# A change to a kernel

A Trainium2 kernel in raw Bass. Each change is traced through the code before it is run; then its result is given, and at the end why.

## The inputs

From the reference program:

~~~python
kernel_name = 'mk_xattn_ffn_d2_seqx_r4_cd0e2e'
~~~

The reference program's inputs, by name, type and shape:

~~~text
x: float32 [16, 256, 256]
itok_S_0_31: int32 [256]
ctx_1024: float32 [16, 256, 256]
mask_1x1xSxS2_fk1: float32 [1, 1, 256, 256]
L0_ffn_w_red: float32 [256, 16]
L0_ffn_wg: float32 [8, 16]
L0_ffn_W1: float32 [8, 256, 512]
L0_ffn_b1: float32 [8, 512]
L0_ffn_W2: float32 [8, 512, 256]
L0_ffn_b2: float32 [8, 256]
L1_xattn_Wq: float32 [256, 256]
L1_xattn_bq: float32 [256]
L1_xattn_Wk: float32 [256, 256]
L1_xattn_bk: float32 [256]
L1_xattn_Wv: float32 [256, 256]
L1_xattn_bv: float32 [256]
L1_xattn_Wo: float32 [256, 256]
L1_xattn_bo: float32 [256]
L1_ffn_gate_w: float32 [1024, 256]
L1_ffn_up_w: float32 [1024, 256]
L1_ffn_down_w: float32 [256, 1024]
L1_ffn_s_in: float32 [1]
L1_ffn_s_in_down: float32 [1]
~~~

## The kernel

This version passes the check below. Parts that the changes do not touch are left out, as marked.

~~~python
from contextlib import ExitStack
import numpy as np
import concourse.bass as bass
from concourse import mybir
ALU = mybir.AluOpType
ACT = mybir.ActivationFunctionType
AX = mybir.AxisListType
F32 = mybir.dt.float32
BF16 = mybir.dt.bfloat16
I32 = mybir.dt.int32
I16 = mybir.dt.int16
U32 = mybir.dt.uint32
P = 128
EPS = 1e-5
# ... lines 15 to 18 left out
class Steps:
    def __init__(self, eng, sem):
        self.eng, self.sem, self.n, self.i, self.per, self.start = eng, sem, 0, None, 0, 0
    def enter(self, i, per):
        self.i, self.per, self.start = i, per, self.n
    def leave(self, times):
        assert self.n - self.start == self.per, (self.n - self.start, self.per)
        self.n = self.start + self.per * times
        self.i = None
    def put(self, ins):
        ins.then_inc(self.sem, 1)
        self.n += 1
        return self.n
    def need(self, n=None):
        n = self.n if n is None else n
        self.eng.wait_ge(self.sem, n if self.i is None else self.i * self.per + n)
# ... lines 35 to 41 stand in the diff
    DC = D // P
    E1 = NB
    E2 = W1.shape[1]
    H2 = W1.shape[3]
    HC2 = H2 // P
    NTILE = NT // P
    GR = wgT.shape[0]
    JS = P // NB
    JU = JS // 2
    PU = P // 2
    NCH = -(-((S + E1 * (JU - 1)) // JU) // 2)
    NCH = -(-NCH // 8) * 8
    NG = NCH // 4
    NIX = NCH + 8
    ROWW = D + E2 + 4
    C_LG, C_MR, C_ID = D, D + E2, D + E2 + 2
    R2 = NT + P
# ... lines 59 to 62 left out
    HD = D // NH
# ... lines 64 to 70 left out
    XB = NB + 1
    rows_d = nc.dram_tensor("rows_by_expert", (E2 * R2 + P, ROWW), F32).ap()
    x2_d = nc.dram_tensor("x_after_ffn", (NT, D), F32).ap()
    es = ExitStack()
    with es:
        def sb(name, shape, dt=F32, stack=es):
            return stack.enter_context(nc.sbuf_tensor(name, shape, dt))
        def sem(name):
# ... lines 79 to 85 stand in the diff
        before = sb("before", [P, P])
        iota_c = sb("iota_c", [P, P])
        iota_r = sb("iota_r", [P, 1])
        iota_ri = sb("iota_ri", [P, 1], I32)
        onesb = sb("onesb", [P, P], BF16)
        beforeb = sb("beforeb", [P, P], BF16)
        jslot = sb("jslot", [P, JS, NB])
        region = sb("region", [P, E2])
# ... lines 94 to 100 stand in the diff
        WoS = sb("WoS", [P, DC, D])
# ... lines 102 to 112 left out
        ea = ExitStack()
        W1s = sb("W1s", [P, E2, DC, H2], F32, ea)
# ... lines 115 to 123 left out
        chkb = sb("chkb", [E1, P], F32, ea)
# ... lines 125 to 129 left out
        sp1 = sb("sp1", [P, 2], F32, ea)
        lmat = sb("lmat", [P, 2, P], F32, ea)
        rmat = sb("rmat", [P, 2, NIX], F32, ea)
        pm16i = sb("pm16i", [P, 1], I32, ea)
        pmS = sb("pmS", [P, 1], F32, ea)
        valid = sb("valid", [P, NIX], F32, ea)
        inv = sb("inv", [P, NIX], F32, ea)
        idxf = sb("idxf", [P, NIX], F32, ea)
        idxu = sb("idxu", [P, NIX], U32, ea)
        nid1 = sb("nid1", [P, NIX], F32, ea)
        ecmp = W2s[0:1, E2 - 2:E2].rearrange("p e c d -> p (e c d)")[:, 0:2 * NIX * E1].rearrange("p (n e) -> p n e", e=E1)
        ecf = sb("ecf", [1, 2 * NIX], F32, ea)
        eci = sb("eci", [1, 2 * NIX], I32, ea)
        wredT_s = sb("wredT_s", [GR, D], F32, ea)
# ... lines 144 to 158 stand in the diff
        amf = sb("amf", [P, 4], F32, ea)
        oh = sb("oh", [P, 4, E2], F32, ea)
        cnt = sb("cnt", [P, E2], F32, ea)
        pq = sb("pq", [P, 4, E2], F32, ea)
        pf = sb("pf", [P, 4], F32, ea)
        pi = sb("pi", [P, 2, 4], U32, ea)
        zi = sb("zi", [1, E2], I32, ea)
        nck = sb("nck", [P, 4, E2], F32, ea)
        ncki = sb("ncki", [P, E2], I32, ea)
        bcmp = sb("bcmp", [1, 2, NSX, E2], F32, ea)
        bt = sb("bt", [1, 4, NSX], F32, ea)
# ... lines 170 to 177 stand in the diff
        num = sb("num", [P, 4, E2], F32, ea)
# ... lines 179 to 203 left out
        cb = sb("cb", [P, DC, S], F32, eg)
# ... lines 205 to 236 left out
        ec.close()
# ... lines 238 to 254 stand in the diff
        s_cb, s_cxn, s_ct, s_cxt, s_ck, s_cke, s_cq, s_cqe, s_cv, s_cve = [
            sem(n) for n in ("s_cb", "s_cxn", "s_ct", "s_cxt", "s_ck", "s_cke", "s_cq", "s_cqe", "s_cv", "s_cve")]
        s_S, s_sub, s_exp, s_pT, s_pTe, s_pv, s_cn, s_cT, s_cTe, s_wo, s_fin = [
            sem(n) for n in ("s_S", "s_sub", "s_exp", "s_pT", "s_pTe", "s_pv", "s_cn", "s_cT", "s_cTe", "s_wo", "s_fin")]
        s_add = sem("s_add")
        s_cdone = sem("s_cdone")
        s_ctx, s_bnd, s_bndA, s_flag, s_vg, s_vn = [sem(n) for n in ("s_ctx", "s_bnd", "s_bndA", "s_flag", "s_vg", "s_vn")]
        n_cb, n_xn, n_ct, n_xt, n_kv, n_kb, n_q, n_qe = [sem(n) for n in ("n_cb", "n_xn", "n_ct", "n_xt", "n_kv", "n_kb", "n_q", "n_qe")]
        n_S, n_add, n_sub, n_exp, n_pT, n_pTe, n_pv = [sem(n) for n in ("n_S", "n_add", "n_sub", "n_exp", "n_pT", "n_pTe", "n_pv")]
        n_cn, n_cT, n_cTe, n_wo, n_fin = [sem(n) for n in ("n_cn", "n_cT", "n_cTe", "n_wo", "n_fin")]
# ... lines 265 to 269 left out
        s_out = sem2("s_out")
        N_CONST = 12
        block = es.enter_context(nc.Block())
        @block.sync
        def _(sp):
            def load_expert(e):
                sp.dma_start(W1s[:, bass.ds(e, 1)], W1[:, bass.ds(e, 1)]).then_inc(s_w, 16)
                sp.dma_start(W2s[:, bass.ds(e, 1)], W2[:, bass.ds(e, 1)]).then_inc(s_w, 16)
            sp.dma_start(itoki[:], itok).then_inc(s_itok, 16)
# ... lines 279 to 289 stand in the diff
            sp.dma_start(WkS[:], WkT).then_inc(s_cw, 16)
# ... lines 291 to 293 left out
            sp.dma_start(bkS[:], bk).then_inc(s_cw, 16)
# ... lines 295 to 316 stand in the diff
                    r = sp.value_load(b_row[0:1, bass.ds(g * 4 + u, 1)], min_val=0, max_val=E2 * R2)
                    sp.dma_start(row[h][:, u, :], rows_d[bass.ds(r, P), :]).then_inc(s_ld[h], 16)
# ... lines 319 to 336 left out
            with sp.Fori(0, NTILE // 4) as i:
                for k in range(2):
                    sp.wait_ge(s_y, i * 4 + (2 * k + 2))
                    sp.dma_start(out[bass.ds(i * 4 * P + 2 * k * P, 2 * P), :].rearrange("(t p) d -> p t d", p=P),
                                 yo[:, k]).then_inc(s_out[k], 16)
            for k in range(2):
                sp.wait_ge(s_out[k], 16 * (NTILE // 4) + 16)
# ... lines 344 to 407 stand in the diff
                        pool.wait_ge(s_x2, i * 8 + (h * 4 + u + 1))
                        pool.sem_inc(s_idle, 1)
                        pool.indirect_dma_start(x2_d, bass.IndirectOffsetOnAxis(ap=niU[:, h, u:u + 1], axis=0),
                                                row[h][:, u, 0:D], None, bounds_check=NT - 1,
                                                oob_is_err=False).then_inc(s_sc2[h], 16)
            pool.wait_ge(s_bnd, 1)
            pool.partition_all_reduce(boundA[:], bound[:], P, bass.bass_isa.ReduceOp.max).then_inc(s_bndA, 1)
# ... lines 415 to 421 left out
            with pool.If(narrow == 1):
# ... lines 423 to 425 left out
                def context(bt, h):
                    pool.tensor_copy(nCB[h][:], ctxs[:, bass.ds(bt, 1), :, S - KW:S].rearrange("p o c s -> p (o c) s")
                                     .unsqueeze(2).broadcast_to([P, DC, 2, KW])).then_inc(n_cb, 1)
# ... lines 429 to 433 left out
                pool.wait_ge(n_kv, NB + 2)
            with pool.Else():
# ... lines 436 to 442 stand in the diff
            pool.drain().then_inc(s_cdone, 1)
# ... lines 444 to 456 left out
        @block.scalar
        def _(act):
            act.wait_ge(s_const, N_CONST)
# ... lines 460 to 489 stand in the diff
                act.dma_start(rows_d[bass.ds(r, P), :], zeros[:]).then_inc(s_zd, 16)
            act.activation(tscr[:], tscr[:], ACT.Gelu)
            def scores_rows(g, h):
                act.wait_ge(s_dl, g + 1)
                act.activation(th[:], dl[:], ACT.Tanh, scale=0.5).then_inc(s_th, 1)
                for p in range(2):
                    act.wait_ge(s_tb, g * 2 + (p + 1))
                    act.copy(xt[h][:, 2 * p:2 * p + 2].rearrange("p u c t -> p (u c t)"), bank[p][:]).then_inc(s_xtb, 1)
# ... lines 498 to 618 left out
            with act.Fori(0, NTILE // 4) as i:
                def hidden_out(u):
                    act.wait_ge(s_hT, i * 4 + (u + 1))
                    act.copy(hqT[:, u % 2].rearrange("p c t -> p (c t)"), bank[6][:].bitcast(BF16)).then_inc(s_hTe, 1)
# ... lines 623 to 626 left out
                for u in range(4):
# ... lines 628 to 684 stand in the diff
                    for v in range(u + 1):
                        pe.matmul(bank[7][:, u * E2:(u + 1) * E2], (beforeb if v == u else onesb)[:], ohb[:, v, :],
                                  start=v == 0, stop=v == u)
# ... lines 688 to 706 stand in the diff
                pe.wait_ge(s_xb, g * 4 + 4)
                for p in range(2):
# ... lines 709 to 715 stand in the diff
                for h in range(2):
# ... lines 717 to 719 left out
                    def up(u):
                        ex = expert(u)
# ... lines 722 to 734 left out
                    def down(u):
                        ex = expert(u)
# ... lines 737 to 990 left out
        def _(v):
            st = Steps(v, s_v)
            tt, ts, red = v.tensor_tensor, v.tensor_scalar, v.tensor_reduce
            def bc(ap, n):
# ... lines 995 to 1021 stand in the diff
            st.link(tt(posq[:], posq[:], ohs[:], ALU.mult))
            st.link(red(pos1[:], posq[:], AX.X, ALU.add))
# ... lines 1024 to 1027 left out
            for c in range(2):
                ts(lmat[:, c, :], jslot[:].rearrange("p j b -> p (j b)"), pos1f[:, 2 + c:3 + c], sp1[:, c:c + 1],
# ... lines 1030 to 1070 stand in the diff
                st.link(ins)
                v.sem_inc(s_idle, 1)
                for u in range(4):
                    ins = v.max_index(i8[:, u, :], m8[:, u, :], R[:, u, C_LG:C_LG + E2])
# ... lines 1075 to 1127 stand in the diff
            st.link(ts(ncki[:], ncki[:], P.bit_length() - 1, None, ALU.logical_shift_right))
# ... lines 1129 to 1142 left out
            st.link(ts(b_exp[:], bt[:, 0], float(E2 - 1), None, ALU.min))
            ts(b_row[:], bt[:, 3], float(E2 * R2), None, ALU.min).then_inc(s_btab, 1)
            v.wait_ge(s_btab, 1)
# ... lines 1146 to 1152 stand in the diff
            red(bound[:, 5:6], maskS[:], AX.XY, ALU.max, apply_absolute_value=True)
            red(mrow[:, 0, :], maskS[:, :, 0:S - KW], AX.X, ALU.max)
            st.link(red(mrow[:, 1, :], maskS[:, :, S - KW:S], AX.X, ALU.max))
            st.link(tt(mrow[:, 2, :], mrow[:, 0, :], mrow[:, 1, :], ALU.subtract))
            red(bound[:, 6:7], mrow[:, 2, :], AX.X, ALU.max).then_inc(s_bnd, 1)
            v.wait_ge(s_w, 16 * (2 * E2 + 2))
            def prepare(g, h, idx):
                R = row[h]
                v.wait_ge(s_ld[h], idx * 64 + 64)
# ... lines 1162 to 1168 stand in the diff
                v.tensor_copy(niU[:, h, :], niF[:, 1, :])
# ... lines 1170 to 1176 left out
                v.sem_inc(s_idle, 1)
            prepare(0, 0, 0)
            with v.Fori(0, NG2 // 2) as i:
                st.enter(i, 2 * 8)
                for h in range(2):
# ... lines 1182 to 1184 left out
                    def hidden(u):
                        ex = expert(u)
# ... lines 1187 to 1447 left out
            def group(g, last_results):
                rows_norm(g + 1)
                v.wait_ge(s_h, g * 4 + 4)
                scales([rows4, pair(0), pair(1)])
                rows_values()
                if last_results:
                    results(g - 1)
                values(*((hq[p][:], pair(p)[0], wraw[:, p, :], 2, NB2, 4 * NBX + 2 * NB2 * p, s_hu, s_hq) for p in range(2)))
# ... lines 1456 to 1467 left out
def kernel(x, itok_S_0_31, ctx_1024, mask_1x1xSxS2_fk1, L0_ffn_w_red, L0_ffn_wg, L0_ffn_W1, L0_ffn_b1, L0_ffn_W2,
# ... lines 1469 to 1473 left out
    A = np.asarray
    B, S, D = x.shape
    NH, HD = 16, D // 16
# ... lines 1477 to 1483 left out
    bv[:, 0:HD] = A(L1_xattn_bv).reshape(NH, HD)
    FF = L1_ffn_gate_w.shape[0]
    arrays = {
# ... lines 1487 to 1492 stand in the diff
        "W1": c(A(L0_ffn_W1).reshape(8, D // P, P, -1).transpose(2, 0, 1, 3)),
        "b1": c(A(L0_ffn_b1)),
        "W2": c(A(L0_ffn_W2).reshape(8, -1, P, D).transpose(2, 0, 1, 3)),
# ... lines 1496 to 1517 left out
~~~

## The check

Each version is built for the chip and then run in the instruction-level simulator with its race detector on. The run must end, and the outputs must be finite and agree with the reference within bounds. A version can fail by a data race, a semaphore race, a deadlock, NaN or inf, wrong values, a read of memory that it has not written, or a refusal by the build. The simulator fills memory that was never written with NaN and refuses most reads of bytes that still belong to an earlier tile.

## Change 1, to the kernel above

~~~diff
--- before.py
+++ after.py
@@ -35,7 +35,7 @@
     def link(self, ins):
         self.put(ins)
         self.need()
-def two_layers_kernel(nc, x, itok, ctxT, mask, w_redT, wgT, W1, b1, W2, b2,
+def two_layers_kernel(nc, x, itok, ctxT, ctxO, mask, w_redT, wgT, W1, b1, W2, b2,
                       WqT, bq, WkT, bk, WvT, bv, WoT, bo, gate_w, up_w, down_w, s_in, s_in_down, out):
     NT, D = x.shape
     NB, S = ctxT.shape[1], ctxT.shape[3]
@@ -79,7 +79,10 @@
             return es.enter_context(nc.semaphore(name))
         def sem2(name):
             return [sem(f"{name}{h}") for h in range(2)]
-        bank = [es.enter_context(nc.psum_tensor(f"bank{i}", [P, 512], F32)) for i in range(8)]
+        bank = [es.enter_context(nc.psum_tensor(f"bank{i}", [P, 512], F32)) for i in range(2)]
+        quad = es.enter_context(nc.psum_tensor("quad", [P, 4, 512], F32))
+        bank += [quad[:, i] for i in range(4)]
+        bank += [es.enter_context(nc.psum_tensor(f"bank{i}", [P, 512], F32)) for i in range(6, 8)]
         ident = sb("ident", [P, P])
         identb = sb("identb", [P, P], BF16)
         ones = sb("ones", [P, P])
@@ -94,7 +97,8 @@
         zeros = sb("zeros", [P, ROWW])
         epsc = sb("epsc", [P, 1])
         tscr = sb("tscr", [P, 1])
-        ctxs = sb("ctxs", [P, XB, DC, S])
+        CW = S + 2 * E2
+        ctxs = sb("ctxs", [P, XB, DC, CW])
         WqS = sb("WqS", [P, DC, D])
         WkS = sb("WkS", [P, DC, D])
         WvS = sb("WvS", [P, DC, NH * VW])
@@ -144,15 +148,18 @@
         wgT_s = sb("wgT_s", [GR, E2], F32, ea)
         wg2 = sb("wg2", [GR, E2], F32, ea)
         rnorm = sb("rnorm", [P, 2, E2], F32, ea)
-        gw = sb("gw", [P, DC, E2], F32, ea)
-        ic = sb("ic", [P, 2, 4], U32, ea)
-        xg = [sb(f"xg{h}", [P, 4, D], F32, ea) for h in range(2)]
-        row = [sb(f"row{h}", [P, 4, ROWW], F32, ea) for h in range(2)]
-        xn = [sb(f"xn{k}", [P, 4, D], F32, ea) for k in range(2)]
-        xt = [sb(f"xt{k}", [P, 4, DC, P], F32, ea) for k in range(2)]
+        wmean = sb("wmean", [GR, 2], F32, ea)
+        gwp = sb("gwp", [P, DC, 32], F32, ea)
+        xg = [sb(f"xg{h}", [P, 4, D], F32, ea) for h in range(3)]
+        row = [sb(f"row{h}", [P, 4, ROWW], F32, ea) for h in range(3)]
+        xn0 = sb("xn0", [P, 4, D], F32, ea)
+        xts = sb("xts", [P, 2, 4, DC, P], F32, ea)
+        xt = [xts[:, k] for k in range(2)]
         bst = sb("bst", [P, 2, 4, 6], F32, ea)
-        mv = sb("mv", [P, 4, 2], F32, ea)
-        rs = sb("rs", [P, 4], F32, ea)
+        mv = sb("mv", [P, 2, 4, 2], F32, ea)
+        rs = sb("rs", [P, 2, 4], F32, ea)
+        nmr = sb("nmr", [P, 2, 4], F32, ea)
+        lgt = sb("lgt", [P, 4, E2], F32, ea)
         ohb = sb("ohb", [P, 4, E2], BF16, ea)
         m8 = sb("m8", [P, 4, 8], F32, ea)
         i8 = sb("i8", [P, 4, 8], U32, ea)
@@ -170,8 +177,11 @@
         b_row = sb("b_row", [1, NSX], I32, ea)
         b_exp = sb("b_exp", [1, NSX], I32, ea)
         hid = sb("hid", [P, 4, H2], F32, ea)
-        xz = hid[:].rearrange("p u h -> p (u h)").rearrange("p (u z c t) -> p u z c t", u=4, z=2, c=DC)
+        xz = [hid[:].rearrange("p u h -> p (u h)").rearrange("p (u z c t) -> p u z c t", u=4, z=2, c=DC),
+              xts[:].rearrange("p k u c t -> p (k u c t)").rearrange("p (u z c t) -> p u z c t", u=4, z=2, c=DC)]
+        ctxN = W1s[:].rearrange("p e c h -> p (e c h)").rearrange("p (e c d) -> p e c d", e=NB, c=DC)
         hidT = sb("hidT", [P, 2, HC2, P], F32, ea)
+        gexT = hidT[:].rearrange("p k c t -> p k (c t)")
         lmx = sb("lmx", [P, 4], F32, ea)
         dl = sb("dl", [P, 4, E2], F32, ea)
         th = sb("th", [P, 4, E2], F32, ea)
@@ -238,17 +248,20 @@
         s_const, s_itok, s_w, s_gatew, s_zero0 = sem("s_const"), sem("s_itok"), sem("s_w"), sem("s_gatew"), sem("s_zero0")
         s_v, s_p = sem("s_v"), sem("s_p")
         s_pe0, s_dv0, s_sq0 = sem("s_pe0"), sem("s_dv0"), sem("s_sq0")
-        s_tab, s_ic = sem("s_tab"), sem("s_ic")
-        s_gath, s_scat = sem2("s_gath"), sem2("s_scat")
-        s_st, s_sd, s_xn, s_t, s_xt = sem2("s_st"), sem2("s_sd"), sem2("s_xn"), sem2("s_t"), sem2("s_xt")
-        s_mm, s_x1, s_lg, s_oh, s_rk, s_pos = sem("s_mm"), sem("s_x1"), sem("s_lg"), sem("s_oh"), sem("s_rk"), sem("s_pos")
+        s_tab = sem("s_tab")
+        s_gath, s_scat = [[sem(f"{n}{k}") for k in range(3)] for n in ("s_gath", "s_scat")]
+        s_st, s_sd = sem2("s_st"), sem2("s_sd")
+        s_nmr, s_xn, s_t, s_xt = sem("s_nmr"), sem("s_xn"), sem("s_t"), sem("s_xt")
+        s_ctn, s_cen, s_gw, s_gwc, s_ge1, s_get, s_ge2, s_gex, s_eci = [
+            sem(n) for n in ("s_ctn", "s_cen", "s_gw", "s_gwc", "s_ge1", "s_get", "s_ge2", "s_gex", "s_eci")]
+        s_mm, s_x1, s_oh, s_rk, s_pos = sem("s_mm"), sem("s_x1"), sem("s_oh"), sem("s_rk"), sem("s_pos")
         s_ziv, s_zd, s_btab = sem("s_ziv"), sem("s_zd"), sem("s_btab")
         s_ld, s_sc2 = sem2("s_ld"), sem2("s_sc2")
         s_dl, s_th, s_xb, s_tb, s_xtb = sem("s_dl"), sem("s_th"), sem("s_xb"), sem("s_tb"), sem("s_xtb")
         s_h1, s_hb, s_ge, s_ht, s_hte, s_o, s_ot, s_x2 = (sem("s_h1"), sem("s_hb"), sem("s_ge"), sem("s_ht"), sem("s_hte"),
                                                           sem("s_o"), sem("s_ot"), sem("s_x2"))
         s_bdone = sem("s_bdone")
-        s_free, s_idle = sem("s_free"), sem("s_idle")
+        s_idle = sem("s_idle")
         s_cw, s_kbz = sem("s_cw"), sem("s_kbz")
         s_cx = [sem(f"s_cx{k}") for k in range(NTILE // 4)]
         s_cst, s_csd = sem("s_cst"), sem("s_csd")
@@ -279,11 +292,13 @@
             sp.dma_start(wredT_s[:], w_redT).then_inc(s_gatew, 16)
             sp.dma_start(wgT_s[:], wgT).then_inc(s_gatew, 16)
             for b0 in range(0, NB, 4):
-                sp.dma_start(ctxs[:, b0:b0 + 4], ctxT[:, b0:b0 + 4]).then_inc(s_ctx, 16)
+                sp.dma_start(ctxN[:, b0:b0 + 4], ctxO[:, b0:b0 + 4]).then_inc(s_ctn, 16)
+            for b0 in range(0, NB, 4):
+                sp.dma_start(ctxs[:, b0:b0 + 4, :, 0:S], ctxT[:, b0:b0 + 4]).then_inc(s_ctx, 16)
             sp.wait_ge(s_const, N_CONST)
             sp.dma_start(rows_d[E2 * R2:E2 * R2 + P, :], zeros[:]).then_inc(s_zero0, 16)
-            for h in range(2):
-                sp.wait_ge(s_gath[h], 64)
+            for k in range(3):
+                sp.wait_ge(s_gath[k], 64)
             sp.dma_start(b1s[:], b1.rearrange("e h -> (e h)").partition_broadcast(P).rearrange("p (e h) -> p e h", e=E2)).then_inc(s_w, 16)
             sp.dma_start(b2s[:], b2.rearrange("e h -> (e h)").partition_broadcast(P).rearrange("p (e h) -> p e h", e=E2)).then_inc(s_w, 16)
             sp.dma_start(WqS[:], WqT).then_inc(s_cw, 16)
@@ -295,22 +310,18 @@
             sp.dma_start(bvS[:], bv.partition_broadcast(P)).then_inc(s_cw, 16)
             sp.dma_start(boS[:], bo.partition_broadcast(P)).then_inc(s_cw, 16)
             sp.dma_start(maskS[:], mask).then_inc(s_cw, 16)
-            for e in range(E2 - NG // 2):
+            sp.wait_ge(s_ge1, 2)
+            for e in range(E2):
+                sp.wait_ge(s_x1, 2 * e + 2)
                 load_expert(e)
-            sp.sem_inc(s_free, 2)
-            with sp.Fori(0, NG // 2) as i:
-                for h in range(2):
-                    sp.wait_ge(s_scat[h], i * 64 + 64)
-                    sp.sem_inc(s_free, 1)
-                load_expert(i + (E2 - NG // 2))
             sp.wait_ge(s_ziv, 1)
             for e in range(0, E2, 2):
                 r = sp.value_load(zi[0:1, e:e + 1], min_val=0, max_val=E2 * R2)
                 sp.dma_start(rows_d[bass.ds(r, P), :], zeros[:]).then_inc(s_zd, 16)
             sp.wait_ge(s_zero0, 16)
             sp.wait_ge(s_btab, 1)
-            for h in range(2):
-                sp.wait_ge(s_scat[h], 64 * (NG // 2))
+            for k in range(3):
+                sp.wait_ge(s_scat[k], 64 * len(range(k, NG, 3)))
             sp.wait_ge(s_zd, 16 * E2)
             def load_group(g, h):
                 for u in range(4):
@@ -344,64 +355,60 @@
         @block.gpsimd
         def _(pool):
             st = Steps(pool, s_p)
-            pool.memset(ident[:], 0.0)
-            pool.memset(ones[:], 1.0)
-            pool.memset(zeros[:], 0.0).then_inc(s_const, 1)
-            st.link(pool.memset(epsc[:], EPS))
+            pool.iota(iota_c[:], pattern=[[1, P]], base=0, channel_multiplier=0,
+                      allow_small_or_imprecise_dtypes=True).then_inc(s_const, 1)
+            st.link(pool.memset(ones[:], 1.0))
+            pool.affine_select(out=before[:], in_=ones[:], compare_op=ALU.is_gt, fill=0.0, base=0,
+                               pattern=[[1, P]], channel_multiplier=-1).then_inc(s_const, 1)
+            pool.iota(jslot[:], pattern=[[1, JS], [0, NB]], base=0, channel_multiplier=0,
+                      allow_small_or_imprecise_dtypes=True).then_inc(s_const, 1)
+            pool.iota(sp1[:], pattern=[[P, 2]], base=1, channel_multiplier=1,
+                      allow_small_or_imprecise_dtypes=True).then_inc(s_const, 1)
+            pool.iota(iota_ri[:], pattern=[[0, 1]], base=0, channel_multiplier=1).then_inc(s_const, 1)
+            st.link(pool.memset(ident[:], 0.0))
             pool.affine_select(out=ident[:], in_=ident[:], compare_op=ALU.not_equal, fill=1.0, base=0,
                                pattern=[[-1, P]], channel_multiplier=1).then_inc(s_const, 1)
-            pool.affine_select(out=before[:], in_=ones[:], compare_op=ALU.is_gt, fill=0.0, base=0,
-                               pattern=[[1, P]], channel_multiplier=-1).then_inc(s_const, 1)
-            pool.iota(iota_c[:], pattern=[[1, P]], base=0, channel_multiplier=0,
-                      allow_small_or_imprecise_dtypes=True).then_inc(s_const, 1)
+            pool.memset(epsc[:], EPS)
+            pool.memset(tscr[:], 1.0)
+            pool.memset(gwp[:], 0.0).then_inc(s_const, 1)
+            pool.memset(zeros[:], 0.0).then_inc(s_const, 1)
             pool.iota(iota_r[:], pattern=[[0, 1]], base=0, channel_multiplier=1,
-                      allow_small_or_imprecise_dtypes=True).then_inc(s_const, 1)
-            pool.iota(iota_ri[:], pattern=[[0, 1]], base=0, channel_multiplier=1).then_inc(s_const, 1)
-            pool.iota(jslot[:], pattern=[[1, JS], [0, NB]], base=0, channel_multiplier=0,
                       allow_small_or_imprecise_dtypes=True).then_inc(s_const, 1)
             pool.iota(region[:], pattern=[[R2, E2]], base=0, channel_multiplier=0,
                       allow_small_or_imprecise_dtypes=True).then_inc(s_const, 1)
-            pool.memset(tscr[:], 1.0).then_inc(s_const, 1)
-            pool.wait_ge(s_const, 9)
+            pool.wait_ge(s_const, 10)
             pool.tensor_copy(identb[:], ident[:])
             pool.tensor_copy(onesb[:], ones[:])
             pool.tensor_copy(beforeb[:], before[:]).then_inc(s_const, 1)
-            pool.iota(sp1[:], pattern=[[P, 2]], base=1, channel_multiplier=1,
-                      allow_small_or_imprecise_dtypes=True).then_inc(s_const, 1)
             st.link(pool.affine_select(out=ownh[:], in_=ones[:, 0:HG], compare_op=ALU.is_ge, fill=0.0, base=0,
                                        pattern=[[-HD, HG]], channel_multiplier=1))
             st.link(pool.affine_select(out=ownh[:], in_=ownh[:], compare_op=ALU.is_ge, fill=0.0, base=HD - 1,
                                        pattern=[[HD, HG]], channel_multiplier=-1))
+            pool.memset(hid[:], 0.0)
+            pool.memset(xts[:], 0.0)
             pool.memset(ctxs[:, NB:XB], 0.0).then_inc(s_const, 1)
-            def gather(g, h):
-                pool.tensor_copy(ic[:, h, :], idxu[:, bass.ds(g * 4, 4)]).then_inc(s_ic, 1)
-                pool.wait_ge(s_ic, g + 1)
+            def gather(g):
                 pool.sem_inc(s_idle, 1)
                 for u in range(4):
-                    pool.indirect_dma_start(xg[h][:, u, :], None, x,
-                                            bass.IndirectOffsetOnAxis(ap=ic[:, h, u:u + 1], axis=0)).then_inc(s_gath[h], 16)
-            pool.wait_ge(s_tab, 1)
-            for h in range(2):
-                gather(h, h)
-            def scatter(g, h):
+                    pool.indirect_dma_start(xg[g % 3][:, u, :], None, x,
+                                            bass.IndirectOffsetOnAxis(ap=idxu[:, 4 * g + u:4 * g + u + 1], axis=0)).then_inc(s_gath[g % 3], 16)
+            def scatter(g):
                 pool.wait_ge(s_pos, g + 1)
                 pool.sem_inc(s_idle, 1)
                 for u in range(4):
-                    pool.indirect_dma_start(rows_d, bass.IndirectOffsetOnAxis(ap=pi[:, h, u:u + 1], axis=0),
-                                            row[h][:, u, :], None, bounds_check=E2 * R2 - 1,
-                                            oob_is_err=False).then_inc(s_scat[h], 16)
-            def gather_ahead(g, h):
-                pool.wait_ge(s_x1, g * 2 + 2)
-                gather(g + 2, h)
-            gather_ahead(0, 0)
-            with pool.Fori(0, NG // 2 - 1) as i:
-                for h in range(2):
-                    gather_ahead(i * 2 + (h + 1), 1 - h)
-                    scatter(i * 2 + h, h)
-            scatter(NG - 2, 0)
-            scatter(NG - 1, 1)
-            pool.wait_ge(s_gath[0], 64 * (NG // 2) + 64)
-            pool.wait_ge(s_gath[1], 64 * (NG // 2))
+                    pool.indirect_dma_start(rows_d, bass.IndirectOffsetOnAxis(ap=pi[:, g % 2, u:u + 1], axis=0),
+                                            row[g % 3][:, u, :], None, bounds_check=E2 * R2 - 1,
+                                            oob_is_err=False).then_inc(s_scat[g % 3], 16)
+            pool.wait_ge(s_tab, 1)
+            for g in range(3):
+                gather(g)
+            for g in range(NG):
+                if g:
+                    scatter(g - 1)
+                if g + 3 < NG:
+                    pool.wait_ge(s_x1, 2 * g + 2)
+                    gather(g + 3)
+            scatter(NG - 1)
             with pool.Fori(0, NG2 // 2) as i:
                 for h in range(2):
                     for u in range(4):
@@ -436,7 +443,7 @@
                 pool.sem_inc(s_cv, 1)
                 with pool.Fori(0, NB) as b:
                     pool.wait_ge(s_cv, b + 1)
-                    pool.tensor_copy(cb[:], ctxs[:, bass.ds(b, 1), :, :].rearrange("p o c s -> p (o c) s")).then_inc(s_cb, 1)
+                    pool.tensor_copy(cb[:], ctxs[:, bass.ds(b, 1), :, 0:S].rearrange("p o c s -> p (o c) s")).then_inc(s_cb, 1)
                 pool.wait_ge(s_cv, NB + 1)
             pool.wait_ge(s_wmx, 1)
             pool.partition_all_reduce(gmx[:, 3:6], gmx[:, 0:3], P, bass.bass_isa.ReduceOp.max).then_inc(s_war, 1)
@@ -460,30 +467,43 @@
             act.activation(tscr[:], epsc[:], ACT.Sqrt)
             act.wait_ge(s_pe0, 1)
             act.activation(rnorm[:, 0, :], bank[7][:, 0:E2], ACT.Sqrt).then_inc(s_sq0, 1)
-            def evacuate(g, k):
+            act.wait_ge(s_gw, 1)
+            for c in range(DC):
+                ins = act.copy(ctxs[:, 0:NB, c, S:S + E2], gwp[:, c, 0:E2].unsqueeze(1).broadcast_to([P, NB, E2]))
+            ins.then_inc(s_gwc, 1)
+            for b in range(2):
+                act.wait_ge(s_ge1, b + 1)
+                act.copy(gexT[:, b, :], bank[4 + b]).then_inc(s_get, 1)
+            def evacuate(g):
                 for p in range(2):
-                    act.wait_ge(s_t[k], g * 2 + (p + 1))
-                    if k == 0:
-                        for z in range(2):
-                            ins = act.copy(xz[:, 2 * p:2 * p + 2, z, :, z * PU:(z + 1) * PU],
-                                           bank[p][:].rearrange("p (u c t) -> p u c t", u=2, c=DC)[..., z * PU:(z + 1) * PU])
-                        ins.then_inc(s_xt[0], 1)
-                        continue
-                    act.copy(xt[k][:, 2 * p:2 * p + 2].rearrange("p u c t -> p (u c t)"), bank[4 * k + p][:]).then_inc(s_xt[k], 1)
-            def deviations(g, k, h):
+                    act.wait_ge(s_t, g * 2 + (p + 1))
+                    for z in range(2):
+                        ins = act.copy(xz[g % 2][:, 2 * p:2 * p + 2, z, :, z * PU:(z + 1) * PU],
+                                       bank[p][:].rearrange("p (u c t) -> p u c t", u=2, c=DC)[..., z * PU:(z + 1) * PU])
+                    ins.then_inc(s_xt, 1)
+            def deviations(g, k):
                 act.wait_ge(s_st[k], g + 1)
-                var = row[h][:, :, C_MR + 1] if k else mv[:, :, 1]
+                var = row[g % 3][:, :, C_MR + 1] if k else mv[:, g % 2, :, 1]
                 act.activation(var, var, ACT.Sqrt, bias=epsc[:, 0:1]).then_inc(s_sd[k], 1)
-            act.wait_ge(s_tab, 1)
-            deviations(0, 0, 0)
-            evacuate(0, 0)
-            with act.Fori(0, NG // 2) as i:
-                for h in range(2):
-                    g = i * 2 + h
-                    deviations(g + 1, 0, 1 - h)
-                    evacuate(g + 1, 0)
-                    deviations(g, 1, h)
-                    evacuate(g, 1)
+            def normalised(g):
+                act.wait_ge(s_nmr, g + 1)
+                for u in range(4):
+                    ins = act.activation(xn0[:, u, :], xg[g % 3][:, u, :], ACT.Identity, bias=nmr[:, g % 2, u:u + 1],
+                                         scale=rs[:, g % 2, u:u + 1])
+                    if u % 2:
+                        ins.then_inc(s_xn, 1)
+            deviations(0, 0)
+            normalised(0)
+            deviations(1, 0)
+            evacuate(0)
+            normalised(1)
+            for g in range(NG):
+                if g + 1 < NG:
+                    evacuate(g + 1)
+                deviations(g, 1)
+                if g + 2 < NG:
+                    deviations(g + 2, 0)
+                    normalised(g + 2)
             act.wait_ge(s_ziv, 1)
             for e in range(1, E2, 2):
                 r = act.value_load(zi[0:1, e:e + 1], min_val=0, max_val=E2 * R2)
@@ -628,57 +648,66 @@
                     hidden_out(u)
         @block.tensor
         def _(pe):
-            pe.wait_ge(s_const, N_CONST)
+            pe.wait_ge(s_const, 2)
             pe.wait_ge(s_dv0, 1)
-            pe.matmul(bank[7][:, 0:E2], ones[0:GR, :], wg2[:], start=True, stop=True).then_inc(s_pe0, 1)
-            pe.wait_ge(s_dv0, 2)
             pe.matmul(bank[0][:, 0:E1], before[:], ohs[:, 0, :], start=True, stop=True)
             pe.matmul(bank[0][:, E1:2 * E1], before[:], ohs[:, 1, :], start=True, stop=False)
             pe.matmul(bank[0][:, E1:2 * E1], ones[:], ohs[:, 0, :], start=False, stop=True)
             for c in range(2):
                 ins = pe.matmul(bank[1][0:E1, 0:1], ohs[:, c, :], ones[:, 0:1], start=c == 0, stop=c == 1)
             ins.then_inc(s_pe0, 1)
+            pe.wait_ge(s_cen, 1)
+            pe.matmul(bank[7][:, 0:E2], ones[0:GR, :], wg2[:], start=True, stop=True).then_inc(s_pe0, 1)
+            pe.wait_ge(s_dv0, 2)
+            pe.matmul(bank[2][:, 0:E1], chkb[:], before[0:E1, 0:E1], start=True, stop=True)
+            pe.matmul(bank[2][:, E1:2 * E1], chkb[:], before[0:E1, 0:E1], start=True, stop=False)
+            pe.wait_ge(s_const, 6)
+            pe.matmul(bank[2][:, E1:2 * E1], chkb[:], ident[0:E1, 0:E1], start=False, stop=True).then_inc(s_pe0, 1)
             for c in range(DC):
                 ins = pe.matmul(bank[6][:, c * E2:(c + 1) * E2], wredT_s[:, c * P:(c + 1) * P], wgT_s[:], start=True, stop=True)
             ins.then_inc(s_pe0, 1)
             pe.wait_ge(s_dv0, 3)
-            pe.matmul(bank[2][:, 0:E1], chkb[:], before[0:E1, 0:E1], start=True, stop=True)
-            pe.matmul(bank[2][:, E1:2 * E1], chkb[:], before[0:E1, 0:E1], start=True, stop=False)
-            pe.matmul(bank[2][:, E1:2 * E1], chkb[:], ident[0:E1, 0:E1], start=False, stop=True).then_inc(s_pe0, 1)
-            pe.wait_ge(s_dv0, 4)
             for c in range(2):
                 ins = pe.matmul(bank[3][:, 0:NIX], lmat[:, c, :], rmat[:, c, :], start=c == 0, stop=c == 1)
             ins.then_inc(s_pe0, 1)
-            pe.wait_ge(s_tab, 1)
+            pe.wait_ge(s_gw, 1)
+            for b in range(2):
+                pe.wait_ge(s_ctn, 16 * (2 * b + 2))
+                for c in range(DC):
+                    for j in range(4):
+                        e = 8 * b + 2 * j
+                        ins = pe.matmul(bank[4 + b][32 * j:32 * j + 32, :], gwp[:, c, :], ctxN[:, e:e + 2, c, :],
+                                        start=c == 0, stop=c == DC - 1)
+                ins.then_inc(s_ge1, 1)
+            for b in range(2):
+                pe.wait_ge(s_get, b + 1)
+                for n in range(4):
+                    ins = pe.transpose(bank[6 + b][:, n * P:(n + 1) * P], gexT[:, b, n * P:(n + 1) * P], ident[:])
+                ins.then_inc(s_ge2, 1)
+            pe.wait_ge(s_const, N_CONST)
+            pe.wait_ge(s_eci, 1)
             pe.wait_ge(s_ctx, 16 * (NB // 4))
-            def turn(g, k):
+            pe.wait_ge(s_gwc, 1)
+            pe.wait_ge(s_gex, 1)
+            def turn(g):
                 for p in range(2):
-                    pe.wait_ge(s_xn[k], g * 4 + (2 * p + 2))
+                    pe.wait_ge(s_xn, g * 2 + (p + 1))
                     for u in range(2):
                         for c in range(DC):
-                            ins = pe.transpose(bank[4 * k + p][:, (u * DC + c) * P:(u * DC + c + 1) * P],
-                                               xn[k][:, 2 * p + u, c * P:(c + 1) * P], ident[:])
-                    ins.then_inc(s_t[k], 1)
-            def products(g):
-                for u in range(4):
-                    if u % 2 == 0:
-                        pe.wait_ge(s_xt[0], g * 2 + (u // 2 + 1))
-                    o = (u % 2) * D
+                            ins = pe.transpose(bank[p][:, (u * DC + c) * P:(u * DC + c + 1) * P],
+                                               xn0[:, 2 * p + u, c * P:(c + 1) * P], ident[:])
+                    ins.then_inc(s_t, 1)
+            def products(g, p):
+                if g:
+                    pe.wait_ge(s_x1, (g - 1) * 2 + (p + 1))
+                for u in (2 * p, 2 * p + 1):
                     for z in range(2):
-                        ex = pe.value_load(eci[0:1, bass.ds((g * 4 + u) * 2 + z, 1)], min_val=0, max_val=E1 - 1)
+                        ex = pe.value_load(eci[0:1, (g * 4 + u) * 2 + z:(g * 4 + u) * 2 + z + 1], min_val=0, max_val=E1 - 1)
                         for c in range(DC):
-                            ins = pe.matmul(bank[2 + u // 2][:, o:o + D], xz[:, u, z, c, :],
+                            ins = pe.matmul(quad[:, u, 0:CW], xz[g % 2][:, u, z, c, :],
                                             ctxs[:, bass.ds(ex, 1), c, :].rearrange("p o s -> p (o s)"),
                                             start=z + c == 0, stop=z + c == DC)
-                    if u % 2:
-                        ins.then_inc(s_mm, 1)
-            def logits(g):
-                pe.wait_ge(s_xt[1], g * 2 + 2)
-                for u in range(4):
-                    for c in range(DC):
-                        ins = pe.matmul(bank[6][:, u * E2:(u + 1) * E2], xt[1][:, u, c, :], gw[:, c, :],
-                                        start=c == 0, stop=c == DC - 1)
-                ins.then_inc(s_lg, 1)
+                ins.then_inc(s_mm, 1)
             def ranks(g):
                 pe.wait_ge(s_oh, g + 1)
                 for u in range(4):
@@ -688,19 +717,15 @@
                 for v in range(4):
                     ins = pe.matmul(bank[7][:, 4 * E2:5 * E2], onesb[:], ohb[:, v, :], start=v == 0, stop=v == 3)
                 ins.then_inc(s_rk, 1)
-            def group(g, ranks_before=True):
-                products(g)
-                if ranks_before:
+            turn(0)
+            for g in range(NG):
+                pe.wait_ge(s_xt, g * 2 + 2)
+                products(g, 0)
+                if g + 1 < NG:
+                    turn(g + 1)
+                if g:
                     ranks(g - 1)
-                turn(g + 1, 0)
-                turn(g, 1)
-                logits(g)
-            turn(0, 0)
-            group(0, False)
-            with pe.Fori(0, NG // 2 - 1) as i:
-                for h in range(2):
-                    group(i * 2 + (h + 1))
-            group(NG - 1)
+                products(g, 1)
             ranks(NG - 1)
             pe.wait_ge(s_w, 16 * (2 * E2 + 2))
             def rows_in(g, h):
@@ -709,7 +734,7 @@
                     for u in range(2):
                         for c in range(DC):
                             ins = pe.transpose(bank[p][:, (u * DC + c) * P:(u * DC + c + 1) * P],
-                                               xn[0][:, 2 * p + u, c * P:(c + 1) * P], ident[:])
+                                               xn0[:, 2 * p + u, c * P:(c + 1) * P], ident[:])
                     ins.then_inc(s_tb, 1)
             rows_in(0, 0)
             with pe.Fori(0, NG2 // 2) as i:
@@ -995,27 +1020,31 @@
                 return ap.unsqueeze(2).broadcast_to([ap.shape[0], ap.shape[1], n])
             def bm(ap, n):
                 return ap.unsqueeze(1).broadcast_to([ap.shape[0], n, ap.shape[1]])
-            v.wait_ge(s_const, N_CONST)
-            st.link(v.memset(hid[:], 0.0))
-            v.wait_ge(s_gatew, 32)
-            tt(wg2[:], wgT_s[:], wgT_s[:], ALU.mult).then_inc(s_dv0, 1)
             v.wait_ge(s_itok, 16)
             st.link(v.tensor_copy(itf[:], itoki[:]))
             st.link(ts(neg[:], itf[:], 0.0, float(E1), ALU.is_lt, ALU.mult))
             st.link(tt(itf[:], itf[:], neg[:], ALU.add))
             st.link(ts(itf[:], itf[:], 0.0, float(E1 - 1), ALU.max, ALU.min))
+            v.wait_ge(s_const, 1)
+            st.need()
             tt(ohs[:], bm(iota_c[:, 0:E1], 2), bc(itf[:], E1), ALU.is_equal).then_inc(s_dv0, 1)
-            v.wait_ge(s_pe0, 2)
+            v.wait_ge(s_gatew, 32)
+            tt(wg2[:], wgT_s[:], wgT_s[:], ALU.mult)
+            st.link(red(wmean[:, 0:1], wredT_s[:], AX.X, ALU.add))
+            st.link(ts(wmean[:, 1:2], wmean[:, 0:1], 1.0 / D, None, ALU.mult))
+            ts(wredT_s[:], wredT_s[:], wmean[:, 1:2], None, ALU.subtract).then_inc(s_cen, 1)
+            v.wait_ge(s_pe0, 1)
             st.link(ts(chki[:], bank[1][0:E1, 0:1], float(JU - 1), None, ALU.add))
             st.link(ts(chki[:], chki[:], JU.bit_length() - 1, None, ALU.logical_shift_right))
             st.link(v.tensor_copy(chkf[:], chki[:]))
+            v.wait_ge(s_const, 2)
+            st.need()
             ts(chkb[:], ones[0:E1, :], chkf[:, 0:1], None, ALU.mult).then_inc(s_dv0, 1)
-            v.wait_ge(s_sq0, 1)
-            st.link(ts(rnorm[:, 0, :], rnorm[:, 0, :], 1e-4, None, ALU.max))
-            st.link(v.reciprocal(rnorm[:, 1, :], rnorm[:, 0, :]))
+            v.wait_ge(s_const, 5)
+            st.link(ts(pm16i[:], iota_ri[:], NB - 1, None, ALU.bitwise_and))
+            st.link(v.tensor_copy(pmS[:], pm16i[:]))
+            st.link(ts(pmS[:], pmS[:], float(S), -1.0, ALU.mult, ALU.add))
             v.wait_ge(s_pe0, 3)
-            st.link(tt(gw[:], bank[6][:, 0:DC * E2].rearrange("p (c e) -> p c e", c=DC), bm(rnorm[:, 1, :], DC), ALU.mult))
-            v.wait_ge(s_pe0, 4)
             st.link(v.tensor_copy(cse[:].rearrange("p c e -> p (c e)"), bank[2][:, 0:2 * E1]))
             st.link(v.scalar_tensor_tensor(posq[:], bm(cse[:, 0, :], 2), float(JU),
                                            bank[0][:, 0:2 * E1].rearrange("p (c e) -> p c e", c=2), ALU.mult, ALU.add))
@@ -1030,41 +1059,72 @@
                    ALU.is_equal, ALU.mult)
                 ins = ts(rmat[:, c, :], iota_c[:, 0:NIX], pos1f[:, c:c + 1], None, ALU.is_equal)
             ins.then_inc(s_dv0, 1)
-            st.link(ts(pm16i[:], iota_ri[:], NB - 1, None, ALU.bitwise_and))
-            st.link(v.tensor_copy(pmS[:], pm16i[:]))
-            st.link(ts(pmS[:], pmS[:], float(S), None, ALU.mult))
+            v.wait_ge(s_sq0, 1)
+            st.link(ts(rnorm[:, 0, :], rnorm[:, 0, :], 1e-4, None, ALU.max))
+            st.link(v.reciprocal(rnorm[:, 1, :], rnorm[:, 0, :]))
+            v.wait_ge(s_pe0, 4)
+            v.wait_ge(s_const, 7)
+            st.need()
+            tt(gwp[:, :, 0:E2], bank[6][:, 0:DC * E2].rearrange("p (c e) -> p c e", c=DC), bm(rnorm[:, 1, :], DC),
+               ALU.mult).then_inc(s_gw, 1)
+            v.wait_ge(s_pe0, 5)
+            st.link(ts(idxf[:], bank[3][:, 0:NIX], 1.0, pmS[:, 0:1], ALU.max, ALU.add))
+            v.tensor_copy(idxu[:], idxf[:]).then_inc(s_tab, 1)
             st.link(tt(ecmp, bc(iota_c[0:1, 0:2 * NIX], E1), bm(cse[0:1, 1, :], 2 * NIX), ALU.is_ge))
             st.link(red(ecf[:], ecmp, AX.X, ALU.add))
-            st.link(ts(eci[:], ecf[:], float(E1 - 1), None, ALU.min))
-            v.wait_ge(s_pe0, 5)
+            ts(eci[:], ecf[:], float(E1 - 1), None, ALU.min).then_inc(s_eci, 1)
             st.link(ts(valid[:], bank[3][:, 0:NIX], 0.0, None, ALU.is_gt))
             st.link(ts(inv[:], valid[:], -FAR, FAR, ALU.mult, ALU.add))
-            st.link(ts(idxf[:], bank[3][:, 0:NIX], -1.0, 0.0, ALU.add, ALU.max))
-            st.link(ts(idxf[:], idxf[:], pmS[:, 0:1], None, ALU.add))
-            st.link(ts(nid1[:], idxf[:], 1.0, None, ALU.add))
-            st.link(v.tensor_copy(cnt[:], region[:]))
-            for h in range(2):
-                st.link(v.memset(row[h][:, :, C_ID:ROWW], 0.0))
-            v.tensor_copy(idxu[:], idxf[:]).then_inc(s_tab, 1)
-            def stats1(g, h, idx):
-                v.wait_ge(s_gath[h], idx * 64 + 64)
-                for u in range(4):
-                    ins = v.bn_stats(bst[:, 0, u, :], xg[h][:, u, :])
+            ts(nid1[:], idxf[:], 1.0, None, ALU.add)
+            v.wait_ge(s_const, 10)
+            v.tensor_copy(cnt[:], region[:])
+            for k in range(3):
+                st.link(v.memset(row[k][:, :, C_ID:ROWW], 0.0))
+            for b in range(2):
+                v.wait_ge(s_ge2, b + 1)
+                for q in range(2):
+                    ins = v.tensor_copy(ctxs[:, 8 * b + q:8 * b + q + 7:2, :, S + E2:CW],
+                                        bank[6 + b][:, 2 * q * P:(2 * q + 2) * P]
+                                        .rearrange("p (c j e) -> p j c e", c=DC, e=32)[..., 0:E2])
+            ins.then_inc(s_gex, 1)
+            def stats1(g):
+                v.wait_ge(s_gath[g % 3], 64 * (g // 3) + 64)
+                for u in range(4):
+                    ins = v.bn_stats(bst[:, 0, u, :], xg[g % 3][:, u, :])
                 st.link(ins)
                 v.sem_inc(s_idle, 1)
                 for u in range(4):
-                    ins = v.bn_aggr(mv[:, u, :], bst[:, 0, u, :])
+                    ins = v.bn_aggr(mv[:, g % 2, u, :], bst[:, 0, u, :])
                 ins.then_inc(s_st[0], 1)
-            def norm1(g, h):
+            def inverses(g):
                 v.wait_ge(s_sd[0], g + 1)
-                st.link(v.reciprocal(rs[:], mv[:, :, 1]))
-                for u in range(4):
-                    ts(xn[0][:, u, :], xg[h][:, u, :], mv[:, u, 0:1], rs[:, u:u + 1], ALU.subtract, ALU.mult).then_inc(s_xn[0], 1)
-            stats1(0, 0, 0)
-            norm1(0, 0)
-            def choice(g, R):
-                v.wait_ge(s_lg, g + 1)
-                st.link(v.tensor_copy(R[:, :, C_LG:C_LG + E2], bank[6][:, 0:4 * E2].rearrange("p (u e) -> p u e", u=4)))
+                st.link(v.reciprocal(rs[:, g % 2, :], mv[:, g % 2, :, 1]))
+                v.scalar_tensor_tensor(nmr[:, g % 2, :], mv[:, g % 2, :, 0], -1.0, rs[:, g % 2, :],
+                                       ALU.mult, ALU.mult).then_inc(s_nmr, 1)
+            def sums(g, p):
+                R = row[g % 3]
+                v.wait_ge(s_mm, g * 2 + (p + 1))
+                tt(R[:, 2 * p:2 * p + 2, 0:D], xg[g % 3][:, 2 * p:2 * p + 2, :], quad[:, 2 * p:2 * p + 2, 0:D], ALU.add)
+                for u in (2 * p, 2 * p + 1):
+                    ins = v.scalar_tensor_tensor(lgt[:, u, :], quad[:, u, S:S + E2], mv[:, g % 2, u, 1:2],
+                                                 quad[:, u, S + E2:CW], ALU.mult, ALU.add)
+                ins.then_inc(s_x1, 1)
+            def row_stats(g):
+                R = row[g % 3]
+                v.wait_ge(s_x1, g * 2 + 2)
+                for u in range(4):
+                    ins = v.bn_stats(bst[:, 1, u, :], R[:, u, 0:D])
+                st.link(ins)
+                v.sem_inc(s_idle, 1)
+                for u in range(4):
+                    ins = v.bn_aggr(R[:, u, C_MR:C_MR + 2], bst[:, 1, u, :])
+                ins.then_inc(s_st[1], 1)
+                v.tensor_copy(R[:, :, C_ID], nid1[:, 4 * g:4 * g + 4])
+            def choice(g):
+                R = row[g % 3]
+                v.wait_ge(s_sd[1], g + 1)
+                st.link(v.reciprocal(R[:, :, C_MR + 1], R[:, :, C_MR + 1]))
+                st.link(tt(R[:, :, C_LG:C_LG + E2], lgt[:], bc(R[:, :, C_MR + 1], E2), ALU.mult))
                 v.sem_inc(s_idle, 1)
                 for u in range(4):
                     ins = v.max(m8[:, u, :], R[:, u, C_LG:C_LG + E2])
@@ -1075,53 +1135,33 @@
                 st.link(ins)
                 st.link(v.tensor_copy(amf[:], i8[:, :, 0]))
                 st.link(tt(oh[:], bm(iota_c[:, 0:E2], 4), bc(amf[:], E2), ALU.is_equal))
-                tt(ohb[:], oh[:], bc(valid[:, bass.ds(g * 4, 4)], E2), ALU.mult).then_inc(s_oh, 1)
-            def places(g, h):
+                tt(ohb[:], oh[:], bc(valid[:, 4 * g:4 * g + 4], E2), ALU.mult).then_inc(s_oh, 1)
+            def places(g):
                 v.wait_ge(s_rk, g + 1)
                 st.link(tt(pq[:], bank[7][:, 0:4 * E2].rearrange("p (u e) -> p u e", u=4), bm(cnt[:], 4), ALU.add))
                 st.put(tt(cnt[:], cnt[:], bank[7][:, 4 * E2:5 * E2], ALU.add))
                 st.link(tt(pq[:], pq[:], ohb[:], ALU.mult))
                 st.link(red(pf[:], pq[:], AX.X, ALU.add))
-                st.link(tt(pf[:], pf[:], inv[:, bass.ds(g * 4, 4)], ALU.add))
-                v.tensor_copy(pi[:, h, :], pf[:]).then_inc(s_pos, 1)
-            def group(g, h, gathers, before=True):
-                R = row[h]
-                if before:
-                    choice(g - 1, row[1 - h])
-                else:
-                    v.wait_ge(s_t[0], 2)
-                stats1(g + 1, 1 - h, gathers)
-                norm1(g + 1, 1 - h)
-                v.wait_ge(s_free, g + 1)
-                for p in range(2):
-                    v.wait_ge(s_mm, g * 2 + (p + 1))
-                    tt(R[:, 2 * p:2 * p + 2, 0:D], xg[h][:, 2 * p:2 * p + 2, :],
-                       bank[2 + p][:].rearrange("p (u d) -> p u d", u=2), ALU.add).then_inc(s_x1, 1)
-                v.wait_ge(s_x1, g * 2 + 2)
-                for u in range(4):
-                    ins = v.bn_stats(bst[:, 1, u, :], R[:, u, 0:D])
-                st.link(ins)
-                v.sem_inc(s_idle, 1)
-                for u in range(4):
-                    ins = v.bn_aggr(R[:, u, C_MR:C_MR + 2], bst[:, 1, u, :])
-                ins.then_inc(s_st[1], 1)
-                v.tensor_copy(R[:, :, C_ID], nid1[:, bass.ds(g * 4, 4)])
-                v.wait_ge(s_sd[1], g + 1)
-                st.link(v.reciprocal(R[:, :, C_MR + 1], R[:, :, C_MR + 1]))
-                for u in range(4):
-                    ts(xn[1][:, u, :], R[:, u, 0:D], R[:, u, C_MR:C_MR + 1], R[:, u, C_MR + 1:C_MR + 2],
-                       ALU.subtract, ALU.mult).then_inc(s_xn[1], 1)
-                if before:
-                    places(g - 1, 1 - h)
-            group(0, 0, 0, False)
-            with v.Fori(0, NG // 2 - 1) as i:
-                st.enter(i, 2 * 14)
-                for h in range(2):
-                    group(i * 2 + (h + 1), 1 - h, i + 1)
-                st.leave(NG // 2 - 1)
-            group(NG - 1, 1, NG // 2)
-            choice(NG - 1, row[1])
-            places(NG - 1, 1)
+                st.link(tt(pf[:], pf[:], inv[:, 4 * g:4 * g + 4], ALU.add))
+                v.tensor_copy(pi[:, g % 2, :], pf[:]).then_inc(s_pos, 1)
+            for g in range(2):
+                stats1(g)
+                inverses(g)
+            for g in range(NG):
+                if g >= 3:
+                    v.wait_ge(s_scat[g % 3], 64 * (g // 3))
+                sums(g, 0)
+                if g:
+                    places(g - 1)
+                sums(g, 1)
+                row_stats(g)
+                if g + 2 < NG:
+                    stats1(g + 2)
+                choice(g)
+                if g + 2 < NG:
+                    inverses(g + 2)
+            places(NG - 1)
+            v.wait_ge(s_pos, NG)
             v.tensor_copy(zi[:], cnt[0:1, :]).then_inc(s_ziv, 1)
             st.link(tt(nck[:, 0, :], cnt[:], region[:], ALU.subtract))
             st.link(ts(ncki[:], nck[:, 0, :], float(P - 1), None, ALU.add))
@@ -1146,7 +1186,7 @@
             v.wait_ge(s_cw, 16 * 9)
             st.link(ts(maskS[:], maskS[:], -1.0e9, None, ALU.mult))
             st.link(v.memset(bound[:], 0.0))
-            for n, a in enumerate((WqS[:], WkS[:], ctxs[:, 0:NB].rearrange("p b c s -> p (b c) s"))):
+            for n, a in enumerate((WqS[:], WkS[:], ctxs[:, 0:NB, :, 0:S].rearrange("p b c s -> p (b c) s"))):
                 red(bound[:, n:n + 1], a, AX.XY, ALU.max, apply_absolute_value=True)
             for n, a in enumerate((bqS[:], bkS[:])):
                 red(bound[:, 3 + n:4 + n], a, AX.X, ALU.max, apply_absolute_value=True)
@@ -1162,7 +1202,7 @@
                 st.link(red(lmx[:], R[:, :, C_LG:C_LG + E2], AX.X, ALU.max))
                 tt(dl[:], R[:, :, C_LG:C_LG + E2], bc(lmx[:], E2), ALU.subtract).then_inc(s_dl, 1)
                 for u in range(4):
-                    ts(xn[0][:, u, :], R[:, u, 0:D], R[:, u, C_MR:C_MR + 1], R[:, u, C_MR + 1:C_MR + 2],
+                    ts(xn0[:, u, :], R[:, u, 0:D], R[:, u, C_MR:C_MR + 1], R[:, u, C_MR + 1:C_MR + 2],
                        ALU.subtract, ALU.mult).then_inc(s_xb, 1)
                 st.link(ts(niF[:, 1, :], R[:, :, C_ID], 0.0, FAR, ALU.is_equal, ALU.mult))
                 st.link(v.scalar_tensor_tensor(niF[:, 1, :], R[:, :, C_ID], -1.0, niF[:, 1, :], ALU.add, ALU.add))
@@ -1487,6 +1527,7 @@
         "x": c(A(x).reshape(B * S, D)),
         "itok": c(A(itok_S_0_31).reshape(S // P, P).T),
         "ctxT": c(A(ctx_1024).transpose(2, 0, 1).reshape(D // P, P, B, S).transpose(1, 2, 0, 3)),
+        "ctxO": c(A(ctx_1024).reshape(B, S // P, P, D).transpose(2, 0, 1, 3)),
         "mask": c(A(mask_1x1xSxS2_fk1).reshape(S // P, P, S).transpose(1, 0, 2)),
         "w_redT": c(A(L0_ffn_w_red).T),
         "wgT": c(A(L0_ffn_wg).T),
~~~

### Trace

1. Hunks in diff order.
- Signature and arrays: a new input `ctxO`.
- PSUM: banks 2 to 5 become slices of `quad`; 0, 1, 6 and 7 stay separate.
- SBUF: `ctxs` rows grow from S to `CW`; `gwp`, `wmean`, `nmr` and `lgt` are new; `xg` and `row` have three slots; `xn0` replaces `xn`; `xts` holds both `xt`; `ctxN` views `W1s`; `gexT` views `hidT`.
- Semaphores: `s_ctn`, `s_cen`, `s_gw`, `s_gwc`, `s_ge1`, `s_get`, `s_ge2`, `s_gex`, `s_eci` and `s_nmr` are new; `s_ic`, `s_lg` and `s_free` go.
- SP: `ctxN` loads, gated expert loads, three-slot waits.
- Pool: constants reordered, static gather and scatter loops.
- ACT: `gwp` copied into `ctxs`, `gexT` copies, `xn0` made here.
- PE: `s_pe0` order changed, G matrices in banks 4 and 5, transposes into 6 and 7, logits as extra product columns.
- DVE: setup reordered, loop unrolled.
- Tail: `xn0` names, `0:S` slices.

2. Sizes. `bank[p]` holds u=2 by DC tiles of 128 columns, so DC=2, D=256. The sum of `xg` with `quad[..., 0:D]` fits S=256. The `ctxN` view gives NB=16, with E2=8 and H2=512: 8·2·512 = 16·2·256 = 8192. CW=272, under the 512 columns of one bank. JU=4, NCH=40, NG=10, NIX=48. SBUF growth is about 6.8 KiB (`ctxs` 2176 B, `xg` 4096, `row` 4288, less `xn` 4096, plus small tiles). The base total cannot be formed from the printed lines.

3. Pool counts. `s_const` gets iota_c 1, before 2, jslot 3, sp1 4, iota_ri 5, ident 6, gwp 7, zeros 8, iota_r 9, region 10, beforeb 11, ctxs 12. `N_CONST = 12` matches. The DVE waits 1, 2, 5, 7 and 10 match iota_c, ones/before, iota_ri, gwp and region. The PE waits 2 and 6 match before and ident. `hid` and `xts` are zeroed ahead of the twelfth increment, and ACT starts after 12. Closed.

4. The `s_pe0` renumbering. PE now issues:
- 1: banks 0 and 1, from `ohs`.
- 2: `pe.wait_ge(s_cen, 1)`, then `pe.matmul(bank[7][:, 0:E2], ones[0:GR, :], wg2[:], ...)`.
- 3: bank 2. 4: bank 6. 5: bank 3.
DVE waits 1 for bank 1, 3 for bank 2, 4 for bank 6 and 5 for bank 3, all right. ACT is the other reader. Its lines are unchanged context: `act.wait_ge(s_pe0, 1)`, then `act.activation(rnorm[:, 0, :], bank[7][:, 0:E2], ACT.Sqrt).then_inc(s_sq0, 1)`. Before the change the bank 7 matmul carried increment 1. Now increment 1 belongs to the `ohs` matmuls.

5. Does anything else order that ACT read after the matmul? ACT's earlier waits shown are `s_const` at 12, which Pool raises, and Pool waits on nothing from PE or DVE there. The matmul depends on `s_cen`, which DVE raises after the `s_gatew` DMAs. No path leads from `s_cen` or from the second `s_pe0` increment to ACT. Issue order on PE does not help, since the matmul comes after the increment ACT waits for. So a PE write and an ACT read of bank 7, partitions 0 to 127, columns 0 to 7, are unordered. The Trainium skill's PSUM page names TensorE write against ScalarE read on one bank and quadrant as a collision, and asks for a semaphore guard by bank. In time, ACT is likely late, because Pool first zeroes `hid`, `xts` and the pad of `ctxs`. The value may then be right, but the pair remains unordered.

6. `s_ctn`. SP issues four loads on it, 64 in all, with no wait between them. PE for b=0 does `pe.wait_ge(s_ctn, 32)` and reads batches 0 to 7. Loads 3 and 4 can supply part of that 32. The skill's DMA page says that completion is not FIFO per issuing engine and that two DMAs in flight on one semaphore can pass a wait early. This is a semaphore race, met later than step 5, because PE first waits for `s_gw`, which itself follows `s_sq0`. For b=1 the wait is the full 64.

7. G matrices. The output `bank[4 + b][32*j:32*j+32, :]` has 32 partitions and 2·256 columns. The four groups interleave over c, but each lies in its own quadrant, where `start` clears only its own bits. Contraction is over s, held on the partitions of `ctxO`. The transpose columns split as (c j e) after taking two n blocks per q, so batch 8b+2j+q matches the strided copy. Logits are sd·(xn0·gw) + xn0·G, scaled by the second inverse deviation; `wredT_s` is centred over D, so the mean drops out. The numbers close.

8. Loop reuse. `turn(g+1)` overwrites banks 0 and 1 after `s_xt` reached 2g+2. `xn0` is rewritten for g+2 after ACT waited on `s_t` of g+1. `evacuate(g+1)` writes `xz[(g+1)%2]` after `turn(g+1)`, which follows all of `products(g-1)` on PE. `gather(g+3)` waits `s_x1` at 2g+2, and DVE has read `xg` by then. For g=9, `evacuate(10)` is skipped. `places(g-1)` needs `ranks(g-1)`, which needs `turn(g+1)`, fed by `inverses(g+1)` of the previous trip. No cycle.

9. `pi` slots. `places(g)` writes `pi[:, g % 2]`, last used by scatter g-2. Inside the loop, trip g waits for scatter g-3 and then runs `places(g-1)`, the matching slot. After the loop, `places(9)` writes slot 1, used by scatter 7. Trip 9 waited `s_scat[0]` at 192, covering scatters 0, 3 and 6; scatter 7 is on `s_scat[1]` and its third completion is not awaited. The removed `v.wait_ge(s_free, g + 1)` at 10 covered scatters 0 to 7. This is a second possible race, on an offset table, depending on when the indirect DMA reads its offsets.

10. SP. `load_expert` waits `s_ge1` at 2 before touching `ctxN`'s bytes in `W1s`. `ecmp` in the last two experts of `W2s` is read by DVE before `s_eci`, long before `s_x1` reaches 14. Closed.

11. Ranking. The unordered bank 7 read by ACT holds on every schedule as a missing edge, and lies earliest. The `s_ctn` wait comes after it, and the `pi` overwrite near the end of routing. The forecast is a data race on PSUM bank 7 between the `wg2` matmul and the Sqrt activation, with the semaphore race on `s_ctn` as the main alternative report.

Verdict before the run: it fails with a data race (chance of passing: 4 in 100).

### Result

The version was refused by the build.

~~~text
AssertionError: scalar_tensor_tensor: in0 and in1 cannot both be in PSUM; an instruction reads at most one non-scalar input from PSUM (copy one to SBUF first)
  line 1556, in kernel: two_layers_kernel(nc, *args)
  line 1015, in two_layers_kernel: @block.vector
  line 1153, in _: sums(g, 0)
  line 1109, in sums: ins = v.scalar_tensor_tensor(lgt[:, u, :], quad[:, u, S:S + E2], mv[:, g % 2, u, 1:2],
~~~

## Trying a fix

The message names `scalar_tensor_tensor` at line 1109, in `sums`, called as `sums(g, 0)` at line 1153. Its in0 `quad[:, u, S:S + E2]` and in1 `quad[:, u, S + E2:CW]` both lie in PSUM, and one instruction may take one. The change added this line with the folded logits. The product must first go to SBUF; `lgt` can hold it, linked before the sum, so no tile is needed. The printed `posq` and `nmr` calls break no such rule. The refusal hid three order gaps that the patch also closes: step 4, ACT needs `s_pe0` at 2 for bank 7; step 6, 32 on `s_ctn` can be filled by later loads, so PE needs all 64; step 9, `places(9)` overwrites the `pi` slot of scatter 7.

~~~diff
--- before.py
+++ after.py
@@ -466,5 +466,5 @@
             act.wait_ge(s_const, N_CONST)
             act.activation(tscr[:], epsc[:], ACT.Sqrt)
-            act.wait_ge(s_pe0, 1)
+            act.wait_ge(s_pe0, 2)
             act.activation(rnorm[:, 0, :], bank[7][:, 0:E2], ACT.Sqrt).then_inc(s_sq0, 1)
             act.wait_ge(s_gw, 1)
@@ -673,5 +673,5 @@
             pe.wait_ge(s_gw, 1)
             for b in range(2):
-                pe.wait_ge(s_ctn, 16 * (2 * b + 2))
+                pe.wait_ge(s_ctn, 16 * (NB // 4))
                 for c in range(DC):
                     for j in range(4):
@@ -1107,7 +1107,8 @@
                 tt(R[:, 2 * p:2 * p + 2, 0:D], xg[g % 3][:, 2 * p:2 * p + 2, :], quad[:, 2 * p:2 * p + 2, 0:D], ALU.add)
                 for u in (2 * p, 2 * p + 1):
-                    ins = v.scalar_tensor_tensor(lgt[:, u, :], quad[:, u, S:S + E2], mv[:, g % 2, u, 1:2],
-                                                 quad[:, u, S + E2:CW], ALU.mult, ALU.add)
-                ins.then_inc(s_x1, 1)
+                    ins = ts(lgt[:, u, :], quad[:, u, S:S + E2], mv[:, g % 2, u, 1:2], None, ALU.mult)
+                st.link(ins)
+                tt(lgt[:, 2 * p:2 * p + 2, :], lgt[:, 2 * p:2 * p + 2, :], quad[:, 2 * p:2 * p + 2, S + E2:CW],
+                   ALU.add).then_inc(s_x1, 1)
             def row_stats(g):
                 R = row[g % 3]
@@ -1161,4 +1162,5 @@
                 if g + 2 < NG:
                     inverses(g + 2)
+            v.wait_ge(s_scat[NG % 3], 64 * (NG // 3))
             places(NG - 1)
             v.wait_ge(s_pos, NG)
~~~

Each DVE instruction now reads one PSUM tensor, and the link orders the product before the sum; `s_x1` still rises once per `sums`. The 20 extra links lie outside any DVE loop, so no `per` count moves, and no space is added. `s_scat[1]` reaches 192 with scatters 1, 4 and 7, all issued before `places(9)`, so no cycle arises. The risk is a further fault in the large change, or in left-out code, that the refusal hid. Chance of passing: 62 in 100.

The patched version passed the check.

The run confirms that with the product put into `lgt` first the version builds and passes; it was not run on a chip. The patch removes the fault itself: each instruction that forms the logits in `sums` now takes one tensor input from PSUM. The three wait hunks were not tested alone, so the pass does not prove that each was needed. The full `s_ctn` wait gives up an overlap: the first G matrices can no longer start while loads 3 and 4 are in flight. The folded logits stay.

## Why change 1 failed

The deciding rule stands in the message, and the Trainium skill's PSUM page states it too: a VectorE instruction takes at most one tensor input from PSUM, and pointer scalars such as `mv[:, g % 2, u, 1:2]` do not count. Before the change PE formed finished logits in bank 6, and `choice` moved them to SBUF with a `tensor_copy` of one PSUM input. The neighbouring `tt` in `sums` was always legal, since `xg` is in SBUF.

On a chip. The build refuses this version, so no program exists and nothing reaches a chip.

The trace in hindsight. Step 7 went wrong. It accepted the logits as arithmetic ("The numbers close") and never quoted the instruction that forms them, nor asked which memory each operand lives in. Step 1 had already recorded that banks 2 to 5 become slices of `quad`, so the printed lines were enough to forecast a refusal. Step 11 went wrong with it: it ranked only races, and its forecast of a data race as the outcome was false.

The race in steps 4 and 5 is supported by the printed lines, though no run showed it: ACT waited on `s_pe0` at 1 while the `wg2` matmul carries increment 2. It could not come first, because the build stops earlier. Step 2's growth recounts to about 6.7 KiB, not 6.8, with no effect on the verdict.

To carry over. When a change has a VectorE instruction read PSUM, list the memory of each non-scalar input and allow at most one in PSUM. Do this before weighing races, since a refusal by the build comes before them.
